# A change to a kernel

A Trainium2 kernel in Tile. Each change is traced through the code before it is run; then its result is given, and at the end why.

## The inputs

From the reference program:

~~~python
kernel_name = 'mk_adj_preln_d1_adj_768_a9e594'
def setup_inputs(seed: int = 0):
    np.random.seed(seed)
    _w = jnp.asarray
    def _rec_inputs():
        import jax
        import jax.numpy as jnp
        _gk = jax.random.key(seed)
        x = -0.0004039 + 1 * jax.random.normal(jax.random.fold_in(_gk, 1), (128, 64, 768), jnp.float32)
        _a = jax.random.bernoulli(jax.random.fold_in(_gk, 2), 0.0625, (128, 64, 64))
        _a = jnp.logical_or(_a, jnp.swapaxes(_a, -1, -2))
        _a = jnp.logical_or(_a, jnp.eye(64, dtype=bool))
        _af = _a.astype(jnp.float32)
        adj = _af
        return x, adj
    x, adj = _rec_inputs()
    def _L0_gnn_setup():
        import jax, jax.numpy as jnp
        import numpy as np
        B, S, H, L = (32, 512, 768, 2)
        def _layer_norm(z, a, b, eps=0.001):
            mu = jnp.mean(z, axis=-1, keepdims=True)
            sigma = jnp.std(z, axis=-1, keepdims=True, ddof=1)
            return (z - mu) / (sigma + eps) * a + b
        key = jax.random.key(seed)
        ks = jax.random.split(key, 6)
        hidden_state = jax.random.normal(ks[0], (B, S, H), dtype=jnp.float32)
        adjacency_matrix = (jax.random.uniform(ks[1], (B, S, S)) < 0.2).astype(jnp.float32)
        W_left = 0.05 * jax.random.normal(ks[2], (L, H, H), dtype=jnp.float32)
        W_right = 0.05 * jax.random.normal(ks[3], (L, H, H), dtype=jnp.float32)
        W_lin = 0.05 * jax.random.normal(ks[4], (L, H, H), dtype=jnp.float32)
        b_lin = jnp.zeros((L, H), dtype=jnp.float32)
        ln_a = jnp.ones((L, H), dtype=jnp.float32)
        ln_b = jnp.zeros((L, H), dtype=jnp.float32)
        return {'hidden_state': hidden_state, 'adjacency_matrix': adjacency_matrix, 'W_left': W_left, 'W_right': W_right, 'W_lin': W_lin, 'b_lin': b_lin, 'ln_a': ln_a, 'ln_b': ln_b}
    _L0_gnn_all = _L0_gnn_setup()
    _L0_gnn_in = {k: v for k, v in _L0_gnn_all.items() if k in ('W_left', 'W_right', 'W_lin', 'b_lin', 'ln_a', 'ln_b', )}
    del _L0_gnn_all
    return {
        "x": x,
        "adj": adj,
        "L0_gnn_W_left": _L0_gnn_in["W_left"],
        "L0_gnn_W_right": _L0_gnn_in["W_right"],
        "L0_gnn_W_lin": _L0_gnn_in["W_lin"],
        "L0_gnn_b_lin": _L0_gnn_in["b_lin"],
        "L0_gnn_ln_a": _L0_gnn_in["ln_a"],
        "L0_gnn_ln_b": _L0_gnn_in["ln_b"],
    }
~~~

## The kernel

This version passes the check below.

~~~python
import math
from collections import deque
from contextlib import ExitStack
import concourse.bass as bass
import concourse.tile as tile
from concourse import mybir
from concourse._compat import with_exitstack
from concourse.masks import make_identity
F32 = mybir.dt.float32
I32 = mybir.dt.int32
AF = mybir.ActivationFunctionType
ALU = mybir.AluOpType
@with_exitstack
def kernel_body(
    ctx: ExitStack,
    tc: tile.TileContext,
    x: bass.AP,
    adj2: bass.AP,
    w_left: bass.AP,
    w_right: bass.AP,
    w_lin: bass.AP,
    b_lin: bass.AP,
    ln_a: bass.AP,
    ln_b: bass.AP,
    out: bass.AP,
):
    nc = tc.nc
    B, S, H = x.shape
    L = w_lin.shape[0]
    P = 128
    C = H // P
    HH = H // 2
    K2 = 2
    D = K2 * P
    PAIR = P // S
    Q = 4
    T = Q * P
    TH = T // 2
    NB = B * S // T
    assert L == 2 and PAIR == 2 and C == 3 * K2 and TH == D
    EPS_IN, EPS_LN, EPS_ATT = 1e-5, 1e-3, 1e-10
    ISTEMPER = 1.0 / math.sqrt(H)
    const = ctx.enter_context(tc.tile_pool(name="const", bufs=1))
    wpool = ctx.enter_context(tc.tile_pool(name="weights", bufs=1))
    big = ctx.enter_context(tc.tile_pool(name="big", bufs=2))
    stat = ctx.enter_context(tc.tile_pool(name="stat", bufs=4))
    dram = ctx.enter_context(tc.tile_pool(name="dram", bufs=1, space=bass.MemoryType.DRAM))
    ps_st = ctx.enter_context(tc.tile_pool(name="ps_st", bufs=1, space=bass.MemoryType.PSUM))
    ps_aux = ctx.enter_context(tc.tile_pool(name="ps_aux", bufs=2, space=bass.MemoryType.PSUM))
    ctx.enter_context(tc.manual_schedule())
    NBB = T // S
    adj_t = adj2.rearrange("(n h s) j k i -> n h j s (k i)", h=PAIR, s=Q)
    plan = {}
    idle = deque()
    none = [None]
    def put(slot, *fs):
        plan.setdefault(slot, []).extend(fs)
    def put_all(slot, fs, step=1):
        for f in fs:
            if f is not None:
                put(slot, f)
            slot += step
        return slot
    def run(slot):
        if slot in plan:
            for f in plan.pop(slot):
                f()
        elif idle:
            f = idle.popleft()
            if f is not None:
                f()
    SRC = {"l": w_left, "r": w_right, "n": w_lin}
    RAW = {9: (2, 1), 8: (0, 1), 13: (2, 0), 12: (1, 1), 3: (0, 2), 10: (1, 2), 11: (0, 0), 6: (1, 0), 14: (2, 2)}
    W_SUMS = ((9, "+", 9, 8), (5, "+", 8, 13), (8, "+", 8, 12), (0, "+", 8, 13), (4, "+", 3, 10),
              (11, "+", 11, 13), (1, "+", 4, 11), (7, "+", 6, 10), (6, "-", 12, 6), (12, "-", 14, 12),
              (12, "-", 12, 9), (6, "+", 6, 5), (2, "-", 9, 14), (10, "-", 14, 10), (10, "-", 10, 9),
              (3, "+", 3, 11), (7, "+", 7, 3))
    T_SUMS = (("ta", "+", "B0", "B2"), ("u1", "-", "B3", "B2"), ("u2", "-", "u1", "B0"), ("u0", "-", "B5", "B4"),
              ("u3", "-", "B1", "u0"), ("td", "+", "B3", "B4"), ("tb", "-", "B5", "B1"), ("te", "-", "B0", "u3"),
              ("tc", "+", "B1", "u2"), ("tg", "+", "B2", "B4"), ("tf", "+", "B3", "B5"))
    ORDER = ((8, "X", "ta", "+2"), (5, "Z", "u1", "-0+2"), (0, "X", "u2", "+3"), (1, "Y", "u3", "-3"),
             (12, "X", "B3", "-5"), (6, "V", "B0", "-2"), (2, "X", "td", "-4"), (4, "Y", "tb", "+1"),
             (10, "X", "B4", "+0-2"), (7, "V", "B1", "+3"), (3, "X", "u0", "+1-3"), (11, "Y", "te", "+0"),
             (13, "V", "tc", "-1"), (9, "Z", "tg", "+4"), (14, "V", "tf", "+5"))
    FIRST = {0: ("X", 8), 1: ("Z", 5), 3: ("Y", 1), 5: ("V", 6), 9: ("V", 7), 12: ("V", 13)}
    W = {}
    def load_w(l, kind):
        v = SRC[kind][l].rearrange("(c p) o -> p c o", p=P)
        t = W[l, kind] = [wpool.tile([P, K2, D], F32, name=f"w_{kind}_{s}") for s in range(len(ORDER))]
        for s, (i, j) in RAW.items():
            nc.sync.dma_start(t[s], v[:, j * K2:(j + 1) * K2, i * D:(i + 1) * D])
    def centre(l):
        t = W[l, "n"]
        for j in range(3):
            blocks = [s for s, (_, jj) in RAW.items() if jj == j]
            m = stat.tile([P, 3, K2], F32, name="wm", bufs=2)
            def means(blocks=blocks, m=m):
                for n, s in enumerate(blocks):
                    nc.vector.reduce_sum(m[:, n], t[s], axis=mybir.AxisListType.X)
                nc.vector.tensor_add(m[:, 0], m[:, 0], m[:, 1])
                nc.vector.tensor_add(m[:, 0], m[:, 0], m[:, 2])
                nc.vector.tensor_scalar_mul(m[:, 0], m[:, 0], 1.0 / H)
            idle.extend(none * (12 if j == 0 else 2))
            idle.append(means)
            for s in blocks:
                idle.extend(none * 3)
                idle.append(lambda s=s, m=m: nc.gpsimd.tensor_sub(
                    t[s], t[s], m[:, 0].unsqueeze(2).to_broadcast([P, K2, D])))
    def added(eng, o, sign, a, b):
        (eng.tensor_add if sign == "+" else eng.tensor_sub)(o, a, b)
    def sums_w(l, kind, eng):
        t = W[l, kind]
        return [lambda o=o, s=s, a=a, b=b: added(eng, t[o], s, t[a], t[b]) for o, s, a, b in W_SUMS]
    def later(fs, apart):
        for f in fs:
            idle.extend(none * apart)
            idle.append(f)
    HT, TS = {}, {}
    cols = []
    def tokens_of(key):
        ht = HT[key]
        r = {f"B{2 * j + t}": ht[:, j * K2:(j + 1) * K2, t * TH:(t + 1) * TH] for j in range(3) for t in range(2)}
        r.update(TS.get(key, {}))
        return r
    def sums_t(key, eng=nc.gpsimd):
        ts = TS[key] = {}
        def one(o, s, m, n):
            t = big.tile([P, K2, TH], F32, name="ts", bufs=13)
            b = tokens_of(key)
            added(eng, t, s, b[m], b[n])
            ts[o] = t
        return [lambda x=x: one(*x) for x in T_SUMS]
    def put_sums_t(key, first, step, base):
        fs = sums_t(key)
        put_all(first, fs[:5], step)
        for f, s in zip(fs[5:], (21, 22, 23, 24, 25, 27)):
            put(max(base + s, first + 5 * step), f)
    def read(p, to, i, seen):
        what = ORDER[i][3]
        for n in range(0, len(what), 2):
            sign, o = what[n], int(what[n + 1])
            if o not in seen:
                seen.add(o)
                nc.scalar.activation(to(o), p, AF.Copy, scale=1.0 if sign == "+" else -1.0)
            else:
                added(nc.vector, to(o), sign, to(o), p)
    def column(name, src):
        t = const.tile([P, C], F32, name=name)
        nc.sync.dma_start(t, src.rearrange("(c p) -> p c", p=P))
        return t
    KEPT = [[dram.tile([P, C, T], F32, name=f"h{l}_{u}") for u in range(NB)] for l in range(L)]
    ROWS = [dram.tile([NBB, S, H], F32, name=f"z_{u}") for u in range(NB)]
    ATT = [[dram.tile([P, Q, S], F32, name=f"att{l}_{u}") for u in range(NB)] for l in range(L)]
    ident = const.tile([P, P], F32, name="ident")
    make_identity(nc, ident)
    eps_in = const.tile([P, 1], F32, name="eps_in")
    nc.gpsimd.memset(eps_in, EPS_IN)
    floor = const.tile([P, 1], F32, name="floor")
    nc.gpsimd.memset(floor, 1e-30)
    diff = const.tile([P, S], I32, name="diff")
    tri = const.tile([P, 2, S], F32, name="tri")
    for h in range(PAIR):
        r = slice(h * S, (h + 1) * S)
        nc.gpsimd.iota(diff[r], pattern=[[-1, S]], base=0, channel_multiplier=1)
    nc.vector.tensor_scalar(tri[:, 0, :], diff, 0.0, None, op0=ALU.is_le)
    nc.vector.tensor_scalar(tri[:, 1, :], diff, 0.0, None, op0=ALU.is_gt)
    def mean_var(mv, halves):
        st = stat.tile([P, 2, 6], F32, name="st")
        for n in range(2):
            nc.vector.bn_stats(st[:, n, :], halves[n])
        nc.vector.bn_aggr(mv, st)
    XR = {}
    def load_rows(l, u, pool, engines=(nc.sync, nc.sync)):
        XR[l, u] = []
        if (l, u) == (0, 0):
            rows = x.rearrange("(n k h) s f -> n k (h s) f", k=Q, h=PAIR)
            for g in range(2):
                t = pool.tile([P, 2, H], F32, name="x", bufs=2)
                for k in range(2):
                    engines[k].dma_start(t[:, k, :], rows[0, 2 * g + k])
                    XR[l, u].append(t[:, k, :])
            return
        for g in range(2):
            t = pool.tile([P, 2, H], F32, name="x", bufs=2)
            for a in range(4):
                i = 4 * g + a
                src = x[u * NBB + i] if l == 0 else ROWS[u][i]
                nc.sync.dma_start(t[a * 32:(a + 1) * 32], src.rearrange("(k j) h -> j k h", k=2))
            XR[l, u].extend([t[:, 0, :], t[:, 1, :]])
    def load_h(which, l, u):
        ht = HT[which, l, u] = big.tile([P, C, T], F32, name="ht")
        nc.sync.dma_start(ht, KEPT[l][u])
    def affine(which, l, u, step=1):
        def part(c0):
            for c in range(c0, c0 + step):
                ht = HT[which, l, u][:, c, :]
                nc.scalar.activation(ht, ht, AF.Relu, bias=cols[1][:, c:c + 1], scale=cols[0][:, c:c + 1])
        return [lambda c=c: part(c) for c in range(0, C if l else 0, step)]
    def transpose_rows(l, u, pool):
        key, xr, todo = (1, l, u), XR[l, u], []
        if l == 0:
            mv = stat.tile([P, Q, 2], F32, name="mv0", bufs=2)
            sd = stat.tile([P, Q], F32, name="sd0", bufs=2)
            rs = stat.tile([P, Q], F32, name="rs0", bufs=2)
            nb = stat.tile([P, Q], F32, name="nb0", bufs=2)
            def scale(q0, q1):
                nc.scalar.activation(sd[:, q0:q1], mv[:, q0:q1, 1], AF.Sqrt, bias=eps_in)
                nc.vector.reciprocal(rs[:, q0:q1], sd[:, q0:q1])
                nc.vector.scalar_tensor_tensor(nb[:, q0:q1], mv[:, q0:q1, 0], -1.0, rs[:, q0:q1],
                                               op0=ALU.mult, op1=ALU.mult)
            def norm(q):
                nc.scalar.activation(xr[q], xr[q], AF.Relu, bias=nb[:, q:q + 1], scale=rs[:, q:q + 1])
            stats = [lambda q=q: mean_var(mv[:, q, :], [xr[q][:, :HH], xr[q][:, HH:]]) for q in range(Q)]
            norms = [lambda q=q: norm(q) for q in range(Q)]
            if u:
                for f in stats + [lambda: scale(0, Q)] + norms:
                    todo.extend([f, None])
            else:
                scales = [lambda q=q: scale(q, q + 1) for q in range(Q)]
                todo.append(stats[0])
                for q in range(Q):
                    todo.extend(stats[q + 1:q + 2] + [scales[q], norms[q]])
        if (l, u) == (0, 0):
            ht = HT[key] = big.tile([P, C, T], F32, name="ht")
            def turn(c0):
                p = ps_aux.tile([P, 2, T], F32, name="aux")
                for c in range(2):
                    for q in range(Q):
                        nc.tensor.transpose(p[:, c, q * P:(q + 1) * P],
                                            xr[q][:, (c0 + c) * P:(c0 + c + 1) * P], ident)
                for c in range(2):
                    nc.scalar.copy(ht[:, c0 + c, :].rearrange("p (a g s) -> p g a s", a=4, g=2),
                                   p[:, c].rearrange("p (g a s) -> p g a s", a=4, g=2))
            for c in range(0, C, 2):
                todo.append(lambda c=c: turn(c))
            todo.append(lambda: nc.sync.dma_start(KEPT[l][u], ht))
            return todo
        xb = pool.tile([P, H // 32, Q, 32], F32, name="xb", bufs=1)
        def store():
            to = KEPT[l][u].rearrange("(b i) c t -> i c b t", b=4)
            for a in range(4):
                nc.sync.dma_start(to[:, :, :, a * P:(a + 1) * P],
                                  xb[a * 32:(a + 1) * 32].rearrange("i (c b) q j -> i c b (q j)", b=4))
        for q in range(Q):
            todo.append(lambda q=q: nc.vector.transpose(
                xb[:, :, q, :], xr[q].rearrange("p (b j) -> p b j", j=32)))
            todo.append(None)
        todo.append(store)
        return todo
    def pass_one(l, aside):
        with tc.tile_pool(name=f"one{l}", bufs=2, reuse_waits="tile") as sp:
            ADJ, CHAIN, M = {}, {}, {}
            def load_adj(u):
                ADJ[u] = sp.tile([P, Q, 2, S], F32, name="adj")
                for h in range(PAIR):
                    nc.sync.dma_start(ADJ[u][h * S:(h + 1) * S].rearrange("p s k i -> p s (k i)"), adj_t[u, h])
            def softmax(u):
                return [lambda: next(CHAIN[u], None)] * 7
            def prepare(u):
                todo = transpose_rows(l, u, sp)
                todo.append(lambda: load_h(1, l, u))
                if u + 1 < NB:
                    todo.append(lambda: load_rows(l, u + 1, sp))
                todo.extend(softmax(u - 2) if u > 1 else [])
                todo.append(lambda: load_adj(u))
                todo.extend(none * ((9 if u > 1 else 15) if l else 0))
                return todo + affine(1, l, u)
            def project(u, k, just):
                b, w = lambda: tokens_of((1, l, u)), W[l, "lr"[k]]
                bank, seen = {}, set()
                for i, (at, t, _) in ((i, (o[1], o[2], o[3])) for i, o in enumerate(ORDER)):
                    new = i in FIRST
                    if new:
                        bank[at] = ps_st.tile([P, 2 * TH], F32, name=at)
                    p = bank[at].rearrange("p (g t) -> p g t", g=2)
                    for g in range(2):
                        for c in range(K2):
                            nc.tensor.matmul(p[:, g], w[ORDER[i][0]][:, c, g * P:(g + 1) * P], b()[t][:, c, :],
                                             start=(new and g == c == 0), stop=(c == K2 - 1), skip_group_check=True)
                        if g == 0:
                            run(30 * k + 2 * i)
                    if i == 0 and k == 0:
                        if u:
                            scores(u - 1)
                        M[u] = sp.tile([P, C, NBB, 2, S], F32, name="m", bufs=1)
                    read(p.rearrange("p g (b s) -> p g b s", s=S),
                         lambda o: M[u][:, o // 2 * K2:(o // 2 + 1) * K2, o % 2 * 4:o % 2 * 4 + 4, k, :], i, seen)
                    for f in just.get(i, ()):
                        f()
                    run(30 * k + 2 * i + 1)
            def scores(u):
                ht, m, adj = HT[1, l, u], M[u], ADJ[u]
                p = ps_aux.tile([P, 2, T], F32, name="aux")[:, 0].rearrange("p (q m) -> p q m", q=Q)
                for q in range(Q):
                    for c in range(C):
                        for h in range(PAIR):
                            b = q * PAIR + h
                            nc.tensor.matmul(p[h * S:(h + 1) * S, q, :], ht[:, c, b * S:(b + 1) * S],
                                             m[:, c, b].rearrange("p k j -> p (k j)"),
                                             start=(c == 0), stop=(c == C - 1))
                def chain():
                    wm = sp.tile([P, Q, 2, S], F32, name="wm", bufs=1)
                    for k in range(2):
                        nc.gpsimd.tensor_tensor(wm[:, :, k], adj[:, :, 1 - k],
                                                tri[:, k].unsqueeze(1).to_broadcast([P, Q, S]), op=ALU.mult)
                    yield
                    flat = wm.rearrange("p q k j -> p (q k j)")
                    nc.vector.tensor_tensor(flat, p.rearrange("p q m -> p (q m)"), flat, op=ALU.mult)
                    yield
                    v = adj[:, :, 0, :]
                    nc.vector.tensor_add(v, wm[:, :, 0], wm[:, :, 1])
                    yield
                    nc.scalar.activation(v, v, AF.Exp, scale=ISTEMPER)
                    yield
                    nc.vector.tensor_mul(v, v, adj[:, :, 1, :])
                    s = stat.tile([P, Q], F32, name="s", bufs=2)
                    nc.vector.reduce_sum(s, v, axis=mybir.AxisListType.X)
                    yield
                    nc.vector.tensor_scalar_add(s, s, EPS_ATT)
                    nc.vector.reciprocal(s, s)
                    nc.vector.tensor_tensor(v, v, s.unsqueeze(2).to_broadcast([P, Q, S]), op=ALU.mult)
                    yield
                    at = flat[:, :Q * S].rearrange("p (g q i) -> p g q i", g=2, q=Q)
                    nc.vector.transpose(at.rearrange("p g q i -> p q g i"),
                                        v.rearrange("p q (g j) -> p q g j", g=2))
                    to = ATT[l][u].rearrange("(b g j) q (h i) -> b h g j q i", b=2, g=2, h=2)
                    for a in range(4):
                        for g in range(2):
                            nc.sync.dma_start(to[a // 2, a % 2, g], at[a * 32:(a + 1) * 32, g])
                CHAIN[u] = chain()
            just = {}
            if l == 0:
                load_rows(0, 0, sp, (nc.sync, nc.scalar))
                warm = stat.tile([P, 1], F32, name="warm", bufs=1)
                nc.scalar.activation(warm, eps_in, AF.Sqrt)
                load_w(0, "l")
                load_w(0, "r")
                for f in transpose_rows(0, 0, sp):
                    if f:
                        f()
                t, w = deque(sums_t((1, 0, 0), nc.vector)), deque(sums_w(0, "l", nc.vector))
                needs = ("twww", "t", "wt", "ttwww", "wwww", "w", "tw", "t", "ww", "ww", "", "t", "t", "t", "t")
                for i, what in enumerate(needs):
                    for f in [(t if c == "t" else w).popleft() for c in what]:
                        if i < 3:
                            f()
                        else:
                            just.setdefault(i - 3, []).append(f)
                assert not t and not w
            load_adj(0)
            load_rows(l, 1, sp)
            if l == 0:
                cols.extend([column("a_col", ln_a[0]), column("b_col", ln_b[0])])
            for u in range(NB):
                slot = 0
                if u == 0:
                    if l == 0:
                        rs = sums_w(0, "r", nc.gpsimd)
                        def hold():
                            t = stat.tile([P, 1], F32, name="hold", bufs=1)
                            nc.gpsimd.tensor_copy(t, M[0][:, 0, 4, 0, :1])
                        put(16, hold)
                        for n in range(0, len(rs), 3):
                            put(17 + n // 3, *rs[n:n + 3])
                    slot = 14
                if u + 1 < NB:
                    slot = put_all(slot, prepare(u + 1))
                    nxt = (1, l, u + 1)
                else:
                    put(8, lambda: load_h(2, l, 0))
                    slot = put_all(9, softmax(u - 1) + none * 4 + affine(2, l, 0))
                    nxt = (2, l, 0)
                assert slot <= 47
                put_sums_t(nxt, max(slot, 40), 2 if slot <= 40 else 1, 30)
                if u in aside:
                    aside[u]()
                for k in range(2):
                    project(u, k, just if k == 0 and u == 0 else {})
                assert not plan
            for f in list(idle):
                if f:
                    f()
            idle.clear()
            AHEAD.append(fresh(l, 0, (0, 1)))
            scores(NB - 1)
            for f in softmax(NB - 1):
                f()
    rows = {}
    def row(name, src, n0, n1, to):
        rows[name] = to
        nc.sync.dma_start(to, bass.AP(tensor=src.tensor, offset=src.offset + n0, ap=[[0, P], [1, n1 - n0]]))
    def bias(l):
        t = big.tile([P, 4, D], F32, name="bias", bufs=1)
        for i, to in enumerate((1, 2, 0)):
            row(f"b{i}", b_lin[l], i * D, (i + 1) * D, t[:, to])
        bm = stat.tile([P, 3], F32, name="bm", bufs=1)
        def centred():
            nc.vector.reduce_sum(bm, t[:, :3], axis=mybir.AxisListType.X)
            nc.vector.tensor_add(bm[:, 0:1], bm[:, 0:1], bm[:, 1:2])
            nc.vector.tensor_add(bm[:, 0:1], bm[:, 0:1], bm[:, 2:3])
            nc.vector.tensor_scalar_mul(bm[:, 0:1], bm[:, 0:1], -1.0 / H)
            nc.vector.tensor_scalar_add(t[:, :3], t[:, :3], bm[:, 0:1])
        def combined():
            nc.vector.tensor_add(t[:, 1], t[:, 1], t[:, 0])
            nc.vector.tensor_add(t[:, 3], t[:, 1], t[:, 2])
            for n in (0, 2):
                nc.vector.tensor_scalar_mul(t[:, n], t[:, n], -1.0)
        later([centred, combined], 6)
        return t
    AHEAD = []
    PRELOAD = {0: 0, 3: 1, 5: 2, 9: 3}
    def fresh(l, i, rs):
        bank = ps_st.tile([P, 2 * TH], F32, name=FIRST[i][0])
        b = bank.rearrange("p (r d) -> p r d", r=2)[:, :len(rs)]
        if i in PRELOAD:
            nc.scalar.copy(b, rows["bias", l][:, PRELOAD[i]].unsqueeze(1).to_broadcast([P, len(rs), D]))
        return b
    def pass_two(l, aside):
        last = l == L - 1
        with tc.tile_pool(name=f"two{l}", bufs=2, reuse_waits="tile") as sp:
            if last:
                for name, src in (("a", ln_a), ("b", ln_b)):
                    row(name, src[l], 0, H, sp.tile([P, H], F32, name=name, bufs=1))
            AT, HL = {}, {}
            def load(u):
                if (2, l, u) not in HT:
                    load_h(2, l, u)
                AT[u] = sp.tile([P, Q, S], F32, name="at", bufs=3)
                nc.sync.dma_start(AT[u], ATT[l][u])
            def context(u, r):
                hl, at = HL[u], AT[u]
                lo, hi = slice(0, S), slice(S, P)
                cx = [ps_aux.tile([P, 2, T], F32, name="aux") for _ in range(2)]
                for n in range(2):
                    for (j, k, i) in ((lo, 0, lo), (hi, 0, hi), (lo, 1, hi), (hi, 1, lo)):
                        q = r + 2 * k
                        m = n if j == lo else 1 - n
                        nc.tensor.matmul(cx[k][i, m, :HH], at[j, q, :], hl[j, q, m * HH:(m + 1) * HH],
                                         start=True, stop=True)
                return [c[:, :, :HH] for c in cx]
            def batch(r, k, h):
                return 4 * (h if k == 0 else 1 - h) + r + 2 * k
            XS = {}
            def residual(u, r):
                XS[u, r] = [sp.tile([P, H], F32, name="xr", bufs=4) for _ in range(2)]
                for k in range(2):
                    for h in range(PAIR):
                        nc.sync.dma_start(XS[u, r][k][h * S:(h + 1) * S], x[u * NBB + batch(r, k, h)])
            def finish(u, r):
                cx = context(u, r)
                zs = [sp.tile([P, H], F32, name="z", bufs=4 if last else 3) for _ in range(2)]
                if last and not u and not r:
                    residual(u, r)
                two = "p (n d) -> p n d"
                ss = stat.tile([P, 2], F32, name="ss")
                sd = stat.tile([P, 2], F32, name="sd1")
                rs = stat.tile([P, 2], F32, name="rs1")
                for k in range(2):
                    nc.scalar.activation(zs[k].rearrange(two, n=2), cx[k], AF.Square, accum_out=ss[:, k:k + 1])
                nc.scalar.activation(sd, ss, AF.Sqrt, bias=floor, scale=1.0 / (H - 1.0))
                def inverse():
                    nc.vector.tensor_scalar_add(rs, sd, EPS_LN)
                    nc.vector.reciprocal(rs, rs)
                def scaled(k):
                    if last:
                        nc.vector.scalar_tensor_tensor(
                            zs[k].rearrange(two, n=2), cx[k], rs[:, k:k + 1],
                            rows["a"].rearrange(two, n=2), op0=ALU.mult, op1=ALU.mult)
                        nc.gpsimd.tensor_add(zs[k], zs[k], rows["b"])
                        return
                    nc.scalar.activation(zs[k].rearrange(two, n=2), cx[k], AF.Copy, scale=rs[:, k:k + 1])
                    for h in range(PAIR):
                        nc.sync.dma_start(ROWS[u][batch(r, k, h)], zs[k][h * S:(h + 1) * S])
                def done(k):
                    if last:
                        xs = XS[u, r]
                        nc.vector.scalar_tensor_tensor(xs[k], zs[k], 0.0, xs[k], op0=ALU.max, op1=ALU.add)
                        for h in range(PAIR):
                            nc.sync.dma_start(out[u * NBB + batch(r, k, h)], xs[k][h * S:(h + 1) * S])
                        if k and (u < NB - 1 or r == 0):
                            residual(u + r, 1 - r)
                return [inverse] + [lambda k=k: scaled(k) for k in range(2)] + [lambda k=k: done(k) for k in range(2)]
            def linear(u, rs, base, ends, more):
                b, w = tokens_of((2, l, u)), W[l, "n"]
                if rs[0] == 0:
                    HL[u] = sp.tile([P, Q, H], F32, name="hl", bufs=2)
                hl, seen = HL[u], set()
                bank = {"X": AHEAD.pop()}
                early = {0: 3, 2: 5, 6: 9}
                for i, (s, at, t, _) in enumerate(ORDER):
                    if i in FIRST and i not in PRELOAD:
                        bank[at] = fresh(l, i, rs)
                    p = bank[at]
                    for n, r in enumerate(rs):
                        for c in range(K2):
                            nc.tensor.matmul(p[:, n], b[t][:, c, r * P:(r + 1) * P], w[s][:, c, :],
                                             start=(i in FIRST and i not in PRELOAD and n == c == 0),
                                             stop=(c == K2 - 1), skip_group_check=True)
                        if n == 0:
                            run(base + 2 * i)
                    read(p, lambda o: hl[:, o % 2 * 2 + rs[0]:o % 2 * 2 + rs[0] + len(rs), o // 2 * D:(o // 2 + 1) * D],
                         i, seen)
                    if i in early:
                        bank[FIRST[early[i]][0]] = fresh(l, early[i], rs)
                    if i == 11 and more:
                        AHEAD.append(fresh(l, 0, more))
                    if i in ends:
                        what, slots = ends[i]
                        for f, n in zip(finish(*what), slots):
                            put(n, f)
                    run(base + 2 * i + 1)
            load(0)
            for u in range(NB):
                turn = not last and u >= NB - 2
                if u + 1 < NB:
                    load(u + 1)
                    put_all(9 if u else 15, affine(2, l, u + 1))
                    put_sums_t((2, l, u + 1), 15 if u else 21, 1, 0)
                    if turn:
                        load_rows(1, 0, sp)
                        put_all(10, transpose_rows(1, 0, sp), 2)
                    if u in aside:
                        aside[u]()
                    ends = {}
                    if u:
                        ends = {0: ((u - 1, 0), (6, 7, 8, 11, 12)), 7: ((u - 1, 1), (20, 21, 22, 30, 30))}
                    linear(u, (0, 1), 0, ends, (0, 1) if u + 2 < NB else (0,))
                    for n in sorted(plan):
                        plan[n - 30] = plan.pop(n)
                else:
                    if turn:
                        load_h(1, 1, 0)
                        put_all(22, affine(1, 1, 0))
                        put_sums_t((1, 1, 0), 30, 2, 30)
                    linear(u, (0,), 0, {0: ((u - 1, 0), (12, 13, 15, 19, 21)),
                                        11: ((u - 1, 1), (34, 35, 36, 42, 44))}, (1,))
                    linear(u, (1,), 30, {4: ((u, 0), (50, 51, 52, 56, 58))}, ())
                    for n in sorted(plan):
                        run(n)
                    for f in finish(u, 1):
                        f()
    def one_aside(l):
        def begin():
            load_w(l, "n")
            centre(l)
            later(sums_w(l, "n", nc.gpsimd), 3)
            rows["bias", l] = bias(l)
        return begin
    def two_aside(kind):
        def begin():
            load_w(1, kind)
            later(sums_w(1, kind, nc.gpsimd), 4)
        return begin
    pass_one(0, {1: one_aside(0)})
    pass_two(0, {1: two_aside("l"), 2: two_aside("r")})
    pass_one(1, {1: one_aside(1)})
    pass_two(1, {})
def kernel(x, adj, L0_gnn_W_left, L0_gnn_W_right, L0_gnn_W_lin, L0_gnn_b_lin, L0_gnn_ln_a, L0_gnn_ln_b):
    import numpy as np
    import concourse.bacc as bacc
    from concourse.bass_utils import run_bass_kernel_spmd
    x, adj = np.asarray(x), np.asarray(adj)
    given = {
        "x": x,
        "adj2": np.stack([adj.transpose(0, 2, 1), adj], axis=2),
        "w_left": np.asarray(L0_gnn_W_left).transpose(0, 2, 1),
        "w_right": np.asarray(L0_gnn_W_right).transpose(0, 2, 1),
        "w_lin": np.asarray(L0_gnn_W_lin).transpose(0, 2, 1),
        "b_lin": np.asarray(L0_gnn_b_lin),
        "ln_a": np.asarray(L0_gnn_ln_a),
        "ln_b": np.asarray(L0_gnn_ln_b),
    }
    nc = bacc.Bacc("TRN2", target_bir_lowering=False, num_devices=1)
    arrays, args = {}, []
    for name, a in given.items():
        arrays[f"in_{name}_dram"] = a = np.ascontiguousarray(a)
        args.append(nc.dram_tensor(f"in_{name}_dram", a.shape, mybir.dt.from_np(a.dtype), kind="ExternalInput").ap())
    args.append(nc.dram_tensor("out_0_dram", x.shape, F32, kind="ExternalOutput").ap())
    with tile.TileContext(nc) as tc:
        kernel_body(tc, *args)
    r = run_bass_kernel_spmd(nc, [arrays], core_ids=[0])
    return r.results[0]["out_0_dram"]
~~~

## The check

Each version is built for the chip and then run in the instruction-level simulator with its race detector on. The run must end, and the outputs must be finite and agree with the reference within bounds. A version can fail by a data race, a semaphore race, a deadlock, NaN or inf, wrong values, a read of memory that it has not written, or a refusal by the build. The simulator fills memory that was never written with NaN and refuses most reads of bytes that still belong to an earlier tile. Tile gives a tile its slot at its first write; tiles of one tag take their slots in the order in which the code first writes them, while other ready work may be reordered; a deadlock over slots is found when the kernel is built.

## Change 1, to the kernel above

~~~diff
--- before.py
+++ after.py
@@ -157,6 +157,8 @@
     nc.gpsimd.memset(eps_in, EPS_IN)
     floor = const.tile([P, 1], F32, name="floor")
     nc.gpsimd.memset(floor, 1e-30)
+    for _ in range(2):
+        nc.vector.memset(ps_aux.tile([P, 2, T], F32, name="aux"), 0.0)
     diff = const.tile([P, S], I32, name="diff")
     tri = const.tile([P, 2, S], F32, name="tri")
     for h in range(PAIR):
@@ -295,9 +297,11 @@
                     for c in range(C):
                         for h in range(PAIR):
                             b = q * PAIR + h
-                            nc.tensor.matmul(p[h * S:(h + 1) * S, q, :], ht[:, c, b * S:(b + 1) * S],
-                                             m[:, c, b].rearrange("p k j -> p (k j)"),
-                                             start=(c == 0), stop=(c == C - 1))
+                            mb = m[:, c, b].rearrange("p k j -> p (k j)")
+                            for e in (0, 32):
+                                nc.tensor.matmul(p[h * S + e:h * S + e + 32, q, e:e + 96],
+                                                 ht[:, c, b * S + e:b * S + e + 32], mb[:, e:e + 96],
+                                                 start=(c == 0), stop=(c == C - 1))
                 def chain():
                     wm = sp.tile([P, Q, 2, S], F32, name="wm", bufs=1)
                     for k in range(2):
~~~

### Trace

1. The diff, hunk by hunk.
- Hunk 1 adds two `nc.vector.memset(..., 0.0)`, each on a new tile of tag `aux` in `ps_aux` (bufs=2, `[128, 2, 512]` fp32, two banks per slot).
- Hunk 2 splits each score matmul in `scores` into two, `e` = 0 and 32. Output: partitions `h*64+e : +32`, columns `e:e+96` of block `q`. Stationary operand: 32 columns of `ht`. Moving operand: `mb[:, e:e+96]`.

2. Legality of hunk 1. The memset is an fp32 write to PSUM from VectorE, 1024 elements per partition over two banks, a 4-byte dtype. No tag or size is new, so PSUM stays at X, Y, Z, V (4 banks) plus 2 × 2 `aux` banks = 8. Neither tile has a reader, so each is released after its memset, and no slot cycle forms. The VectorE neighbours are the `tri` `tensor_scalar` instructions, which touch other memory.

3. Legality of hunk 2. K = 128 partitions, M = 32, N = 96. Output start partitions:
- h=0: 0 and 32.
- h=1: 64 and 96.

The Trainium skill, "TensorE: Matmul & The Clock Gate", allows column positions 0/32/64/96 taken from the output's start partition. `b` reaches 7, so the last `ht` slice is 448+32 : 512, which is in range. `mb` has 128 columns, and `32:128` fits.

4. Accumulation groups. `p` is `[:, 0]` of the tile, one bank, with `q` blocks of 128 columns. At c=0 there are four `start=True` matmuls, each in its own quadrant. Can one clear the bits of another? The Trainium skill, "PSUM — Partial Sum Buffer", limits the clear to the bank times the quadrants written, so the four groups are independent. For c=1..5 each adds on its own 96 columns. At q=1, c=0 the start clears the bits of q=0's finished columns, but not their data. The sums are intact through q=3.

5. Which columns are left out?
- Quadrants 0 and 2 (e=0): columns 96:128 of each `q`, that is k=1, j=32..63, rows i=0..31.
- Quadrants 1 and 3 (e=32): columns 0:32, that is k=0, j=0..31, rows i=32..63.

6. Are these masked? `iota` with `pattern=[[-1, S]]` and `channel_multiplier=1` gives `diff` = i − j per half.
- `tri[:, 0]` is `is_le`, 1 where j ≥ i. For k=0, i ≥ 32, j < 32 it is 0.
- `tri[:, 1]` is `is_gt`, 1 where j < i. For k=1, i < 32, j ≥ 32 it is 0.

So `wm` is 0 on the omitted blocks. Any finite value there gives 0 after the product, and the arithmetic matches the old version.

7. Who reads the omitted bytes? `nc.vector.tensor_tensor(flat, p.rearrange("p q m -> p (q m)"), flat, op=ALU.mult)` reads all 512 columns on all 128 partitions of `p`. That includes 4 × 32 columns per quadrant that no matmul of this tile writes.

8. Who writes those bytes under the tile `p`? `p` comes from a fresh `ps_aux.tile(...)` call inside `scores`. The memsets of hunk 1 go to two other tiles, created in the prologue and discarded. The order of `aux` tiles is:
- memset 1, memset 2;
- `turn(0)`, `turn(2)`, `turn(4)` of `transpose_rows(0, 0)`;
- `scores(0)`, called in `project(1, 0)` at i=0.

With two slots, the sixth tile takes a slot last held by a `turn` tile. Its transposes wrote `p[:, c, q*P:(q+1)*P]` for c=0,1 and all four q, so both banks are fully written with finite activations. The omitted blocks of `scores(0)` therefore hold bytes of a `turn` tile. They are neither zeros nor NaN, and nothing writes them under the new tile.

9. When is the read met? `prepare(2)` runs for u=1 and contains `softmax(0)`, since 2 > 1. Its second `next` issues the multiply of step 7 on the tile from `scores(0)`. The simulator refuses most reads of bytes that still belong to an earlier tile, and this `tensor_tensor` read covers such bytes whichever slot was assigned.

10. Later trips. `scores(1)` through `scores(15)` alternate slots and repeat the same gap. In layer 1 the slots hold leftovers of `cx`, whose matmuls write only `:HH` = 384 columns per bank, plus earlier data. These trips come after the one in step 9. On values alone, the memsets keep the slots finite, so 0 × NaN does not arise.

11. Ordering. All new matmuls use row tile 0 with different column tiles, on one queue. Tile orders the VectorE read after the matmul writes to the same bank. No race is introduced.

12. Weighing. The operands are legal, the groups are sound, and the mask would cancel finite leftovers. The certain fault on every schedule is the full-bank read in `chain` of bytes left by a `turn` tile, first at `softmax(0)`. A builder check on interleaved groups or on unread tiles is possible, but no printed line points to one. The forecast is a refused read of another tile's data.

Verdict before the run: it reads memory that it has not written, or goes out of bounds (chance of passing: 14 in 100).

### Result

The version read memory that it had not written, or went out of bounds.

~~~text
RuntimeError: Attempt to read data for psum tensor aux_669 (id: 19) accessed memory that's potentially conflicting with
  - aux_283 (line 228, id: 4)
~~~

## Trying a fix

Steps 7 to 9 found it: `aux_669` is the tile of `scores(0)`, and `aux_283`, line 228, is a `turn` tile whose bytes remain in the omitted blocks. The multiply must read only what the matmuls wrote; `wm` is already zero elsewhere.

~~~diff
--- before.py
+++ after.py
@@ -310,5 +310,9 @@
                     yield
                     flat = wm.rearrange("p q k j -> p (q k j)")
-                    nc.vector.tensor_tensor(flat, p.rearrange("p q m -> p (q m)"), flat, op=ALU.mult)
+                    wf = wm.rearrange("p q k j -> p q (k j)")
+                    for n in range(4):
+                        r, e = slice(n * 32, (n + 1) * 32), n % 2 * 32
+                        nc.vector.tensor_tensor(wf[r, :, e:e + 96], p[r, :, e:e + 96], wf[r, :, e:e + 96],
+                                                op=ALU.mult)
                     yield
                     v = adj[:, :, 0, :]
~~~

Each of the four multiplies covers 32 partitions and columns `e:e + 96` of all four `q`, exactly the matmul outputs. The omitted parts of `wm` stay at the masked zero, so the later add is unchanged. `p` has no other reader. The new risk is partial reads of one bank beside groups split by quadrant; the operands start in equal quadrants. A value fault hidden behind the refused read is possible but unlikely. Chance of passing: 90 in 100.

The patched version passed the check.

The run confirms that the four narrowed multiplies end the refused read and that values agree; the patched version was not run on a chip. It cures the fault and keeps the split matmuls. "The multiply must read only what the matmuls wrote" is too strong: a `memset` of `p` itself inside `scores`, before its matmuls, is another place to mend (not run). The two prologue memsets stay, though no read uses their zeros; no run tested them alone.

## Why change 1 failed

The deciding rule is the simulator's: it refuses most reads of bytes that still belong to an earlier tile, this VectorE multiply's among them, whatever mask is applied to the value. Before the change each matmul wrote `p[h * S:(h + 1) * S, q, :]`, all 128 columns, so the full-bank multiply was covered.

Only the checker objects. The Trainium skill, "PSUM — Partial Sum Buffer", states that a `first_mm` clear leaves unwritten bytes readable with their old data. Here that data is earlier finite results, times a zero mask (not run on a chip).

The trace in hindsight. Step 8 decided it, by giving the memsets to two other tiles, and step 9 placed the read at the second `next` of `softmax(0)`. Steps 8 and 9 hold. Step 10 wrongly credits the memsets with keeping the slots finite: in step 8's order three fully written `turn` tiles follow them on the two slots, so the leftovers are finite without the memsets. The runs settle the doubt in step 12: the build accepted the interleaved groups and the unread memset tiles, which the patched version still holds. The message does not say which `turn` tile held the slot. The finiteness of the leftovers in step 10 was not tested by a run.

To carry over. When a change narrows the region that instructions write in a pooled tile, compare every read of that tile with the written region, partition range by column range. A memset on another tile of the same tag does not count as a write to this tile, even where a mask cancels the values.
